# A change to a kernel

A Trainium2 kernel in raw Bass. Each change is traced through the code before it is run; then its result is given, and at the end why.

## The inputs

The reference program's inputs, by name, type and shape:

~~~text
x: float32 [64, 128, 128]
adj: float32 [64, 128, 128]
L0_gnn_W: float32 [128, 128]
L0_gnn_a: float32 [256]
L1_gnn_W: float32 [128, 128]
L1_gnn_a: float32 [256]
L2_gnn_W_l: float32 [128, 128]
L2_gnn_W_r: float32 [128, 128]
L2_gnn_w_attn: float32 [16]
L3_gnn_widths: float32 [20]
L3_gnn_offsets: float32 [20]
L3_gnn_w_in2f: float32 [128, 128]
L3_gnn_fw1: float32 [20, 128]
L3_gnn_fb1: float32 [128]
L3_gnn_fw2: float32 [128, 128]
L3_gnn_fb2: float32 [128]
L3_gnn_ow1: float32 [128, 128]
L3_gnn_ob1: float32 [128]
L3_gnn_ow2: float32 [128, 128]
L3_gnn_ob2: float32 [128]
~~~

## The kernel

This version passes the check below. Parts that the changes do not touch are left out, as marked.

~~~python
import math
from contextlib import ExitStack
import concourse.bass as bass
from concourse import mybir
FP32 = mybir.dt.float32
BF16 = mybir.dt.bfloat16
I32 = mybir.dt.int32
ALU = mybir.AluOpType
ACT = mybir.ActivationFunctionType
X = mybir.AxisListType.X
B = 64
N = 128
F = 128
H = 8
FH = F // H
R = 20
SLOPE = 0.2
EPS = 1e-5
LOG2 = math.log(2.0)
CUTOFF = 5.0
CUT0 = 1.0
CUT1 = 0.5 * (math.cos(math.pi / CUTOFF) + 1.0)
QUAD = 4
QUADS = B // QUAD
MASKED = 1.0e30
ROUNDER = 1.5 * 2.0 ** 23
RING = 4
STEPS = 8
LAST_STAGE = 4
X3_KEPT = 16 + 16 * B // 2
HE = 2 * FH
TILES = 16
DVE_TILES = [9] * STEPS
ACT_TILES = [1] * STEPS
class Item:
    def __init__(self, turn, offset, body=RING, total=B):
        self.turn, self.offset, self.body, self.total = turn, offset, body, total
        self.static = isinstance(turn, int)
        self.slot4, self.slot2 = offset % 4, offset % 2
    def there(self):
        return not self.static or 0 <= self.body * self.turn + self.offset < self.total
    def count(self, per_item=1, plus=0):
        return (self.body * per_item) * self.turn + (per_item * self.offset + plus)
    def loads(self, slots=RING):
        return (16 * self.body // slots) * self.turn + 16 * (self.offset // slots + 1)
    def columns(self, width=F):
        start = (self.body * width) * self.turn + width * self.offset
        return slice(start, start + width) if self.static else bass.ds(start, width)
    def pick(self, array):
        if self.static:
            return array[self.body * self.turn + self.offset]
        return array[bass.ds(self.body * self.turn + self.offset, 1)].rearrange("a n f -> (a n) f")
class Chain:
    def __init__(self, semaphore, names, turns):
        self.semaphore, self.names, self.turns = semaphore, names.split(), turns
    def after(self, name, outer, turn=0):
        stages = len(self.names)
        index = 0 if name == "start" else self.names.index(name) + 1
        return (stages * self.turns + 1) * outer + stages * turn + (index + 1)
GRAPH_STAGES = """
# ... lines 61 to 70 left out
PAIR_STAGES = "added lrelu summed kept"
ROW_STAGES = """
    offset squares exponents rest radial hidden bias abs exp ln softplus ssp filter
    size cosine raised cut weighed messages kept"""
def wait(engine, semaphore, value, most=None):
    if isinstance(value, int):
        if value <= 0:
            return
        if most is not None:
            value = min(value, most)
    engine.wait_ge(semaphore, value)
def build(nc, x, adj, W0, a0, W1, a1, W_l, W_r, w_attn, widths, offsets, w_in2f, fw1, fb1, fw2, fb2,
          ow1, ob1, ow2, ob2, ident_in, heads_in, out):
    ctx = ExitStack()
    with ctx:
        def sb(name, shape, dt=FP32):
            return ctx.enter_context(nc.sbuf_tensor(name, shape, dt))
        def sem(name):
            return ctx.enter_context(nc.semaphore(name))
        ident = sb("ident", [N, N])
        heads = sb("heads", [F, H])
        raw = sb("raw", [F, 8, F])
# ... lines 93 to 99 left out
        wlT = sb("wlT", [F, F])
        wrT = sb("wrT", [F, F])
        wrnT = sb("wrnT", [F, F])
        sgn = sb("sgn", [F, 4])
        sgn8 = sb("sgn8", [F, H])
        ssum = sb("ssum", [F, 4, 32])
        slin = sb("slin", [F, 16, H])
        rows = sb("rows", [N, H, 16, H], BF16)
        win = sb("win", [F, F])
        w1f = sb("w1f", [R, F])
        w2f = sb("w2f", [F, F])
        ow1s = sb("ow1s", [F, F])
        ow2s = sb("ow2s", [F, F])
# ... lines 113 to 133 left out
        relu1 = sb("relu1", [N, 2, N])
        max1 = sb("max1", [N, 2, N])
        dif1 = sb("dif1", [N, 2, N])
# ... lines 137 to 142 left out
        x2T = sb("x2T", [F, 2, N])
        gl = sb("gl", [F, 2, N])
        gr = sb("gr", [F, 2, N])
        ngr = sb("ngr", [F, 2, N])
        grx = sb("grx", [N, 2, H, HE])
        Z = sb("Z", [F, 2, 4, TILES, N])
        maskb = sb("maskb", [N, 2, N], BF16)
        negmax = sb("negmax", [N, 2, 8])
        prob2 = sb("prob2", [N, 2, 4, N])
        pT = sb("pT", [N, 4, 4, 2, 32])
        sT2 = sb("sT2", [N, 2, 2 * N])
        att2 = sb("att2", [N, 2, H, FH])
        act2 = sb("act2", [N, 2, F])
# ... lines 156 to 167 left out
        bank = [ctx.enter_context(nc.psum_tensor(f"bank{i}", [128, 512], FP32)) for i in range(8)]
        X0, X1, X2, T = bank[0], bank[1], bank[2], bank[3]
        GL = bank[4:6]
        E = bank[6:8]
        s_w = sem("weights_loaded")
        s_ones = sem("ones_set")
        s_own = sem("vector_own_order")
        s_wT = sem("w0_w1_transposed")
        s_wTC = sem("w0_w1_transposed_copied")
        s_wa = sem("w_times_a")
        s_scl = sem("w_l_w_r_scaled")
        s_wlr = sem("w_l_w_r_transposed")
        s_rade = sem("radial_exponents")
        s_rad = sem("radial_values")
        s_hid = sem("filter_hidden")
        s_row = sem("output_row")
        s_hidb = sem("filter_hidden_bias")
        s_soft = sem("filter_softplus")
        s_ssp = sem("filter_ssp")
# ... lines 187 to 210 left out
        s_p1 = sem("projected1")
        s_mx1 = sem("smax_done")
        s_h1 = sem("h1_copied")
        s_u1 = sem("relu1_done")
        s_m1 = sem("max1_done")
        s_d1 = sem("dif1_done")
        s_e1 = sem("prob1_done")
        s_at1 = sem("attended1")
        s_nb1 = sem("nbr1_copied")
        s_rs1 = sem("recip1")
        s_mix1 = sem("mix1_done")
        s_act1 = sem("act1_done")
        s_sm1 = sem("sum1_done")
# ... lines 224 to 229 left out
        s_x2C = sem("x2T_copied")
        s_p2 = sem("projected2")
        s_gl = sem("gl_copied")
        s_gr = sem("gr_copied")
        s_ngr = sem("ngr_copied")
        s_grx = sem("grx_copied")
        s_mb = sem("mask_bias")
        s_zv = sem("tiles_vector")
        s_za = sem("tiles_scalar")
        s_zp = sem("tiles_pool")
        s_zu = sem("tiles_summed")
        s_sc = sem("scores_done")
        s_mx2 = sem("max2_done")
# ... lines 243 to 283 left out
        def last(k):
            return space[:, k * 4 * QUAD * N:(k + 1) * 4 * QUAD * N].rearrange("p (a n) -> p a n", a=4)
        absz, expz, lnz, ssp, res, fin = (last(k) for k in range(6))
        mom = sb("mom", [N, 4, QUAD, 16])
        block = ctx.enter_context(nc.Block())
        def bcast(ap, shape):
            return ap.to_broadcast(shape)
        hidden = [X0, X1, GL[0], GL[1]]
        outs = [X2, T, E[0], E[1]]
        def in_last_phase(engine, period):
            for turn in range(2):
                for u in range(4):
                    period(turn, u)
            with engine.Fori(2, QUADS // 4) as turn:
                for u in range(4):
                    period(turn, u)
            for u in range(5):
                period(QUADS // 4, u)
        def fours_of(turn, u):
            return (Item(turn, u - k, 4, QUADS) for k in range(6))
        def last_phase_sync(sp):
            def period(turn, u):
                a, b, c, d, e, f = fours_of(turn, u)
                if f.there():
                    source = fin[:, f.slot4, :].rearrange("p (g f) -> p g f", g=QUAD)
                    if f.static:
                        first = QUAD * (4 * f.turn + f.offset)
                        to = out[first:first + QUAD]
                    else:
                        to = out[bass.ds(QUAD * 4 * f.turn + QUAD * f.offset, QUAD)]
                    wait(sp, s_by, f.count(plus=1))
                    sp.dma_start(to.rearrange("g n f -> n g f"), source).then_inc(s_store[f.slot4], 16)
# ... lines 316 to 322 left out
            def period(turn, u):
                a, b, c, d, e, f = fours_of(turn, u)
                if a.there():
                    mm(hidden[a.slot4][:, :], ow1s[:, :], agg_all[:, a.columns(QUAD * N)], start=True, stop=True)\
                        .then_inc(s_bz, 1)
                if c.there():
                    wait(pe, s_bmx, c.count(plus=1))
                    for g in range(QUAD):
                        ins = mm(outs[c.slot4][:, g * F:(g + 1) * F], ssp[:, c.slot4, g * N:(g + 1) * N], ow2s[:, :],
                                 start=True, stop=True)
                    ins.then_inc(s_bo, 1)
            in_last_phase(pe, period)
        def last_phase_scalar(act):
            A = nc.scalar.activation
            nc.scalar.preload_act_table_set("natural_log_exp_and_others")
            def period(turn, u):
                a, b, c, d, e, f = fours_of(turn, u)
                def normed(groups):
                    for g in groups:
                        ins = A(fin[:, f.slot4, g * F:(g + 1) * F], res[:, f.slot4, g * F:(g + 1) * F], ACT.Identity,
                                scale=mom[:, f.slot4, g, 9:10], bias=mom[:, f.slot4, g, 10:11])
                    return ins
                if b.there():
                    wait(act, s_bz, b.count(plus=1))
                    wait(act, s_zu, B * STEPS)
                    A(absz[:, b.slot4, :], hidden[b.slot4][:, :], ACT.Abs, bias=vec[:, 6:7]).then_inc(s_ba, 1)
                if f.there():
                    wait(act, s_bnb, f.count(plus=1))
                    wait(act, s_store[f.slot4], f.loads(4))
                    normed((0,))
                if b.there():
                    wait(act, s_ba, b.count(plus=1))
                    A(expz[:, b.slot4, :], absz[:, b.slot4, :], ACT.Exp, scale=-1.0).then_inc(s_be, 1)
                if f.there():
                    normed((1,))
                if b.there():
                    wait(act, s_be, b.count(plus=1))
                    A(lnz[:, b.slot4, :], expz[:, b.slot4, :], ACT.Ln, bias=1.0).then_inc(s_bl, 1)
                if f.there():
                    normed((2, 3)).then_inc(s_by, 1)
            in_last_phase(act, period)
        def last_phase_vector(dve):
            V = nc.vector
            dve.wait_ge(s_x3k[0], X3_KEPT)
            dve.wait_ge(s_x3k[1], X3_KEPT)
            def period(turn, u):
                a, b, c, d, e, f = fours_of(turn, u)
                if c.there():
                    wait(dve, s_bl, c.count(plus=1))
                    V.scalar_tensor_tensor(ssp[:, c.slot4, :], hidden[c.slot4][:, :], vec[:, 8:9], lnz[:, c.slot4, :],
                                           ALU.max, ALU.add).then_inc(s_bmx, 1)
                if d.there():
                    wait(dve, s_bo, d.count(plus=1))
                    wait(dve, s_xr, d.count(plus=1))
                    wait(dve, s_by, d.count(plus=-3))
                    V.tensor_tensor(res[:, d.slot4, :], outs[d.slot4][:, :], x3_all[:, d.columns(QUAD * F)],
                                    ALU.add).then_inc(s_br, 1)
                    wait(dve, s_br, d.count(plus=1))
                    for g in range(QUAD):
                        ins = V.bn_stats(mom[:, d.slot4, g, 0:6], res[:, d.slot4, g * F:(g + 1) * F])
                    ins.then_inc(s_bs, 1)
                    wait(dve, s_bs, d.count(plus=1))
                if e.there():
                    wait(dve, s_brd, e.count(plus=1))
                    V.scalar_tensor_tensor(mom[:, e.slot4, :, 10], mom[:, e.slot4, :, 6], -1.0,
                                           mom[:, e.slot4, :, 9], ALU.mult, ALU.mult).then_inc(s_bnb, 1)
                if d.there():
                    for g in range(QUAD):
                        ins = V.bn_aggr(mom[:, d.slot4, g, 6:8], mom[:, d.slot4, g, 0:6])
                    ins.then_inc(s_bv, 1)
            in_last_phase(dve, period)
        def last_phase_pool(pool):
            G = nc.gpsimd
            pool.wait_ge(s_x3k[0], X3_KEPT)
            pool.wait_ge(s_x3k[1], X3_KEPT)
            def period(turn, u):
                a, b, c, d, e, f = fours_of(turn, u)
                if b.there():
                    kept = x3_all[:, b.columns(QUAD * F)].rearrange("p (g f) -> p g f", g=QUAD)
                    G.tensor_tensor(kept, kept, bcast(rowb[:, :].rearrange("p (k f) -> p k f", k=1), [N, QUAD, F]),
                                    ALU.add).then_inc(s_xr, 1)
                if d.there():
                    wait(pool, s_bv, d.count(plus=1))
                    G.tensor_tensor(mom[:, d.slot4, :, 8], mom[:, d.slot4, :, 7], epses[:, :], ALU.add)\
                        .then_inc(s_bve, 1)
                    wait(pool, s_bve, d.count(plus=1))
                    G.tensor_tensor(mom[:, d.slot4, :, 9], mom[:, d.slot4, :, 8], halves[:, :], ALU.pow)\
                        .then_inc(s_brd, 1)
# ... lines 411 to 422 left out
        def room(cols):
            used[0] += cols
            assert used[0] <= 2 * 4 * TILES * N
            return space[:, used[0] - cols:used[0]]
# ... lines 427 to 441 left out
        def four(ap):
            return ap.rearrange("p (q j) -> p q j", j=N)
# ... lines 444 to 520 left out
        def general_scalar(act):
            A = nc.scalar.activation
# ... lines 523 to 554 left out
                    act.wait_ge(rows3.semaphore, rows3.after("rest", g, i))
# ... lines 556 to 572 left out
        def general_pool(pool):
            G = nc.gpsimd
            done = graph.semaphore
            with pool.Fori(0, B) as g:
                for layer in range(4):
                    pool.wait_ge(done, graph.after(f"var{layer}", g))
                    G.tensor_tensor(g_small[:, 10:11], g_small[:, 9:10], epses[:, 0:1], ALU.add).then_inc(done, 1)
                    pool.wait_ge(done, graph.after(f"vareps{layer}", g))
                    G.tensor_tensor(g_small[:, 11:12], g_small[:, 10:11], halves[:, 0:1], ALU.pow).then_inc(done, 1)
        def general_vector(dve):
            V = nc.vector
            done = graph.semaphore
            def normalize(g, layer):
                dve.wait_ge(done, graph.after(f"added{layer}", g))
                V.bn_stats(g_small[:, 2:8], g_sum).then_inc(done, 1)
                dve.wait_ge(done, graph.after(f"moments{layer}", g))
                dve.sem_inc(done, 1)
                V.bn_aggr(g_small[:, 8:10], g_small[:, 2:8]).then_inc(done, 1)
                dve.wait_ge(done, graph.after(f"rstd{layer}", g))
                V.tensor_scalar(g_x[layer + 1], g_sum, g_small[:, 8:9], g_small[:, 11:12],
                                ALU.subtract, ALU.mult).then_inc(done, 1)
# ... lines 594 to 727 left out
        def find_verdict(dve):
            V = nc.vector
# ... lines 730 to 742 left out
        def sum_verdict(pe):
            pe.wait_ge(s_verdict, 2)
            nc.tensor.matmul(X0[0:1, 0:3], ones[:, 0:1], verdict[:, 3:6], start=True, stop=True).then_inc(s_vsum, 1)
        def where_needed(engine, general):
            engine.wait_ge(s_flag, 1)
            count = engine.value_load(flag[0:1, 0:1])
            with engine.If(count > 0):
                general(engine)
        LOADS = 0
# ... lines 752 to 765 left out
        LOADS = len(weights)
        def load_first(sp, g):
            wait(sp, s_sm0, g.count(plus=-3), B)
            sp.dma_start(xin[:, g.slot4, :], g.pick(x)).then_inc(s_x[g.slot4], 16)
            wait(sp, s_ck, g.count(plus=-3), B)
            wait(sp, s_xaT, g.count(plus=-3), B)
            sp.dma_start(adj_a[:, g.slot4, :], g.pick(adj)).then_inc(s_aa[g.slot4], 16)
        @block.sync
        def _(sp):
# ... lines 775 to 781 left out
            def period(fours, u):
                g = Item(fours, u)
                if g.there():
                    load_first(sp, g)
                g = Item(fours, u - 1)
                if g.there():
                    wait(sp, s_x3T, g.count(plus=-2))
                    sp.dma_start(adj_b[:, g.slot4, :], g.pick(adj)).then_inc(s_ab[g.slot4], 16)
                g = Item(fours, u - 4)
                if g.there():
                    wait(sp, s_x3, g.count(plus=1))
                    sp.dma_start(x3_all[:, g.columns()], x3[:, g.slot2, :]).then_inc(s_x3k[g.slot2], 16)
# ... lines 794 to 805 left out
        def _(pe):
            mm = nc.tensor.matmul
            pe.wait_ge(s_w, 16 * LOADS)
            nc.tensor.transpose(X0[:, 0:F], w0x[:, 0:F], ident[:, :])
            nc.tensor.transpose(X0[:, F:2 * F], w1x[:, 0:F], ident[:, :]).then_inc(s_wT, 1)
            pe.wait_ge(s_wTC, 1)
            mm(X1[:, 0:2], raw[:, 2, :], vec[:, 0:2], start=True, stop=True)
            mm(X1[:, 2:4], raw[:, 3, :], vec[:, 2:4], start=True, stop=True).then_inc(s_wa, 1)
            pe.wait_ge(s_scl, 1)
            nc.tensor.transpose(X2[:, 0:F], raw[:, 4, :], ident[:, :])
            nc.tensor.transpose(X2[:, F:2 * F], raw[:, 5, :], ident[:, :])
            nc.tensor.transpose(X2[:, 2 * F:3 * F], raw[:, 1, :], ident[:, :]).then_inc(s_wlr, 1)
            pe.wait_ge(s_rad, 1)
            pe.wait_ge(s_ones, 1)
            mm(T[:, 0:2], w1f[:, :], radial[:, 6:8], start=True, stop=True)
            mm(T[0:1, F:2 * F], ones[:, 0:1], ow2s[:, :], start=True, stop=True).then_inc(s_hid, 1)
            pe.wait_ge(s_row, 1)
            mm(X1[:, 0:F], act1[:, 0, :], ow2s[:, :], start=True, stop=False)
            mm(X1[:, 0:F], ones[0:1, :], brow[0:1, 0, :], start=False, stop=True).then_inc(s_row, 1)
            pe.wait_ge(s_ssp, 1)
            mm(T[:, 2:4], w2f[:, :], filt[:, 6:8], start=True, stop=True).then_inc(s_fil, 1)
            pe.wait_ge(s_ready, 1)
            def pair_sums(g, step):
                half, t = step // 4, step % 4
                wait(pe, s_zv, g.count(STEPS, step + 1))
                wait(pe, s_za, g.count(STEPS, step + 1))
                wait(pe, s_zp, g.count(STEPS, step + 1))
                if t == 0:
                    wait(pe, s_e2, g.count(2, half - 1))
                for c in range(4):
                    last = mm(E[half][32 * c:32 * c + 32, :], ssum[:, t, :],
                              Z[:, half, t, 4 * c:4 * c + 4, :].rearrange("p q j -> p (q j)"),
                              start=(t == 0), stop=False, skip_group_check=True)
                last.then_inc(s_zu, 1)
            def finish_scores(g, half):
                if half == 0:
                    wait(pe, s_mb, g.count(plus=1))
                mm(E[half][:, :].rearrange("p (q j) -> p q j", q=4), slin[:, :, :].rearrange("p m h -> p (m h)"),
                   bcast(gl[:, g.slot2:g.slot2 + 1, :], [F, 4, N]), start=False, stop=False, skip_group_check=True)
                for q in range(4):
                    last = mm(E[half][:, q * N:(q + 1) * N],
                              rows[:, half * 4 + q, :, :].rearrange("p m h -> p (m h)"), maskb[:, g.slot2, :],
                              start=False, stop=(q == 3), skip_group_check=True)
                last.then_inc(s_sc, 1)
            def transpose_probs(g, half):
                wait(pe, s_e2, g.count(2, half + 1))
                wait(pe, s_pC, g.count(2, half))
                for q in range(4):
                    last = nc.tensor.transpose(T[:, q * N:(q + 1) * N], prob2[:, half, q, :], ident[:, :])
                last.then_inc(s_pT, 1)
            def period(fours, u):
                a, b, c, d, e = (Item(fours, u - k) for k in range(5))
                if a.there():
# ... lines 859 to 861 left out
                    nc.tensor.transpose(X0[:, 0:N], xin[:, a.slot4, :], ident[:, :])
                    nc.tensor.transpose(X0[:, N:2 * N], adj_a[:, a.slot4, :], ident[:, :]).then_inc(s_xaT, 1)
                if e.there():
                    wait(pe, s_x3, e.count(plus=1))
                    pe.wait_ge(s_ab[e.slot4], e.loads())
                    wait(pe, s_mx1, e.count(plus=4), B)
                    nc.tensor.transpose(X2[:, 0:N], x3[:, e.slot2, :], ident[:, :])
                    nc.tensor.transpose(X2[:, N:2 * N], adj_b[:, e.slot4, :], ident[:, :]).then_inc(s_x3T, 1)
                if d.there():
                    pair_sums(d, 7)
# ... lines 872 to 912 left out
                if b.there():
                    wait(pe, s_x2, b.count(plus=1))
                    wait(pe, s_sm0, b.count(plus=2), B)
                    nc.tensor.transpose(X0[:, 0:N], x2[:, b.slot4, :], ident[:, :]).then_inc(s_x2T, 1)
                if c.there():
                    finish_scores(c, 0)
# ... lines 919 to 924 left out
                if a.there():
                    wait(pe, s_x1, a.count(plus=1))
                    wait(pe, s_mix1, a.count())
                    nc.tensor.transpose(X1[:, 0:N], x1[:, a.slot2, :], ident[:, :]).then_inc(s_x1T, 1)
                if c.there():
                    pair_sums(c, 4)
                if b.there():
                    wait(pe, s_x2C, b.count(plus=1))
                    wait(pe, s_zv, b.count(STEPS, -STEPS))
                    mm(GL[b.slot2][:, 0:N], wlT[:, :], x2T[:, b.slot2, :], start=True, stop=True)
                    mm(X0[:, 0:N], wrT[:, :], x2T[:, b.slot2, :], start=True, stop=True)
                    mm(X0[:, N:2 * N], x2T[:, b.slot2, :], wrnT[:, :], start=True, stop=True).then_inc(s_p2, 1)
                if a.there():
                    wait(pe, s_x1C, a.count(plus=1))
                    mm(X1[:, 0:F + 1], x1T[:, a.slot2, :], w1x[:, :], start=True, stop=True)
                    mm(X1[:, 256:384], src1[:, :], x1T[:, a.slot2, :], start=True, stop=True)
                    wait(pe, s_nm2, a.count(plus=-2))
# ... lines 942 to 958 left out
        def _(act):
            A = nc.scalar.activation
# ... lines 961 to 966 left out
            act.wait_ge(s_soft, 1)
            A(filt[:, 2:4], filt[:, 2:4], ACT.Exp, scale=-1.0).then_inc(s_soft, 1)
            act.wait_ge(s_soft, 2)
            A(filt[:, 4:6], filt[:, 2:4], ACT.Ln, bias=1.0).then_inc(s_soft, 1)
            act.wait_ge(s_ready, 1)
            nc.scalar.preload_act_table_set("exp_and_others")
            def tiles(g, step):
                half, t = step // 4, step % 4
                wait(act, s_zu, g.count(STEPS, step + 1 - STEPS))
                for k in range(DVE_TILES[step], DVE_TILES[step] + ACT_TILES[step]):
                    i = 8 * k + step
                    A(Z[:, half, t, k, :], gl[:, g.slot2, :], ACT.Relu, bias=gr[:, g.slot2, i:i + 1])
            def finish_tiles(g, step):
                half, t = step // 4, step % 4
                first = DVE_TILES[step] + ACT_TILES[step]
                wait(act, s_zp, g.count(STEPS, step + 1))
                A(Z[:, half, t, first:TILES, :], Z[:, half, t, first:TILES, :], ACT.Relu).then_inc(s_za, 1)
            def exps(g, half):
                wait(act, s_mx2, g.count(2, half + 1))
                wait(act, s_pT, g.count(2, half - 1))
                for q in range(4):
                    ins = A(prob2[:, half, q, :], E[half][:, q * N:(q + 1) * N], ACT.Exp,
                            bias=negmax[:, g.slot2, half * 4 + q:half * 4 + q + 1])
                ins.then_inc(s_e2, 1)
            def copy_probs(g, half):
                wait(act, s_pT, g.count(2, half + 1))
                wait(act, s_at2, g.count())
                A(pT[:, :, :, half, :].rearrange("p c q k -> p q c k"),
                  T[:, :].rearrange("p (q c k) -> p q c k", q=4, c=4), ACT.Copy).then_inc(s_pC, 1)
            def period(fours, u):
                a, b, c, d, e = (Item(fours, u - k) for k in range(5))
# ... lines 998 to 1007 left out
                    wait(act, s_at1, a.count(plus=-1))
                    A(xa[:, a.slot2, 0:N], X0[:, 0:N], ACT.Copy)
                    A(xa[:, a.slot2, N:2 * N], X0[:, N:2 * N], ACT.Copy,
                      accum_out=deg_all[:, a.columns(1)]).then_inc(s_xaC, 1)
                if b.there():
                    wait(act, s_d1, b.count(plus=1))
                    A(prob1[:, b.slot2, :], dif1[:, b.slot2, :], ACT.Exp, scale=1.0 - SLOPE,
                      bias=small[:, b.slot2, 23:24]).then_inc(s_e1, 1)
                if e.there():
                    wait(act, s_x3T, e.count(plus=2))
                    A(xa3[:, e.slot2, 0:2 * N], X2[:, 0:2 * N], ACT.Copy).then_inc(s_x3C, 1)
                if on:
                    finish_tiles(c, 0)
                    tiles(c, 1)
                if a.there():
                    wait(act, s_p0, a.count(plus=1))
                    A(h0[:, a.slot2, 1:F + 2], X0[:, 0:F + 1], ACT.Copy).then_inc(s_h0, 1)
                if b.there():
                    wait(act, s_at1, b.count(plus=1))
                    A(nbr1[:, b.slot2, :], X1[:, 256:384], ACT.Copy).then_inc(s_nb1, 1)
                if a.there():
                    wait(act, s_h0, a.count(plus=1))
                    A(tanh0[:, a.slot2, :], X0[:, 256:384], ACT.Tanh,
                      bias=h0[:, a.slot2, F + 1:F + 2]).then_inc(s_th, 1)
                if e.there():
                    wait(act, s_y3, e.count(plus=1))
                    A(y3[:, e.slot2, :], X2[:, 0:F], ACT.Copy).then_inc(s_y3C, 1)
                if a.there():
                    wait(act, s_th, a.count(plus=1))
# ... lines 1037 to 1040 left out
                if e.there():
                    wait(act, s_ag3, e.count(plus=1))
                    A(ysum[:, e.slot2, :], X2[:, 256:257], ACT.Copy, scale=filt[:, 8:9]).then_inc(s_ys, 1)
                if d.there():
                    exps(d, 1)
# ... lines 1046 to 1057 left out
                if d.there():
                    wait(act, s_sT2, d.count(plus=1))
                    A(sT2[:, d.slot2, :], X2[:, 0:2 * N], ACT.Copy).then_inc(s_sT2C, 1)
                if on:
                    finish_tiles(c, 4)
                    tiles(c, 5)
                if b.there():
                    wait(act, s_x2T, b.count(plus=1))
                    A(x2T[:, b.slot2, :], X0[:, 0:N], ACT.Copy).then_inc(s_x2C, 1)
                if on:
                    finish_tiles(c, 5)
                    tiles(c, 6)
                if a.there():
                    wait(act, s_x1T, a.count(plus=1))
                    A(x1T[:, a.slot2, :], X1[:, 0:N], ACT.Copy).then_inc(s_x1C, 1)
                if on:
                    finish_tiles(c, 6)
                    tiles(c, 7)
                if a.there():
                    wait(act, s_p1, a.count(plus=1))
                    A(h1[:, a.slot2, 1:F + 2], X1[:, 0:F + 1], ACT.Copy).then_inc(s_h1, 1)
                if c.there():
                    exps(c, 0)
                if a.there():
                    wait(act, s_h1, a.count(plus=1))
                    A(relu1[:, a.slot2, :], X1[:, 256:384], ACT.Relu,
                      bias=h1[:, a.slot2, F + 1:F + 2]).then_inc(s_u1, 1)
                if b.there():
                    wait(act, s_p2, b.count(plus=1))
                    wait(act, s_sc, b.count(2, -2))
                    wait(act, s_zp, b.count(STEPS, -STEPS))
                    wait(act, s_zv, b.count(STEPS, -STEPS))
                    wait(act, s_at2, b.count(plus=-1))
                    A(gl[:, b.slot2, :], GL[b.slot2][:, 0:N], ACT.Copy).then_inc(s_gl, 1)
                    A(gr[:, b.slot2, :], X0[:, 0:N], ACT.Copy).then_inc(s_gr, 1)
                    A(ngr[:, b.slot2, :], X0[:, 0:N], ACT.Copy, scale=-1.0).then_inc(s_ngr, 1)
                    A(grx[:, b.slot2, :, 0:FH], X0[:, N:2 * N].rearrange("p (h f) -> p h f", h=H),
                      ACT.Copy).then_inc(s_grx, 1)
                if a.there():
                    wait(act, s_mx1, a.count(plus=1))
                    A(max1[:, a.slot2, :], X1[:, 256:384], ACT.Relu,
                      bias=small[:, a.slot2, 20:21]).then_inc(s_m1, 1)
                if c.there():
                    copy_probs(c, 0)
# ... lines 1102 to 1111 left out
        def _(dve):
            V = nc.vector
            V.memset(ones[:, :], 1.0).then_inc(s_ones, 1)
            for k in range(2):
                V.memset(h0[:, k, 0:1], 1.0)
                V.memset(h1[:, k, 0:1], 1.0)
                V.memset(grx[:, k, :, FH:HE], 1.0)
                V.memset(xa3[:, k, 2 * N:2 * N + 1], 1.0)
            V.memset(ssum[:, :, :], 0.0).then_inc(s_ones, 1)
            dve.wait_ge(s_w, 16 * LOADS)
            dve.wait_ge(s_wT, 1)
            V.tensor_copy(raw[:, 2:4, :].rearrange("p k f -> p (k f)"), X0[:, 0:2 * F]).then_inc(s_wTC, 1)
            V.tensor_scalar(sgn[:, 0:1], vec[:, 7:8], 0.0, None, ALU.is_gt)
            V.tensor_scalar(sgn[:, 1:2], vec[:, 7:8], 0.0, None, ALU.is_lt).then_inc(s_own, 1)
            dve.wait_ge(s_own, 1)
            V.tensor_tensor(sgn[:, 2:3], sgn[:, 0:1], sgn[:, 1:2], ALU.subtract).then_inc(s_own, 1)
            dve.wait_ge(s_own, 2)
            V.scalar_tensor_tensor(sgn[:, 3:4], sgn[:, 2:3], 1.0 - SLOPE, vec[:, 7:8], ALU.mult, ALU.mult)\
                .then_inc(s_own, 1)
            dve.wait_ge(s_own, 3)
            V.tensor_scalar(raw[:, 4, :], raw[:, 0, :], sgn[:, 3:4], None, ALU.mult)
            V.tensor_scalar(raw[:, 5, :], raw[:, 1, :], sgn[:, 3:4], None, ALU.mult).then_inc(s_scl, 1)
            V.tensor_scalar(sgn8[:, :], heads[:, :], sgn[:, 2:3], None, ALU.mult).then_inc(s_own, 1)
            dve.wait_ge(s_own, 4)
            dve.wait_ge(s_ones, 2)
            for t in range(4):
                V.tensor_copy(ssum[:, t, t * H:(t + 1) * H], sgn8[:, :])
            for m in range(16):
                V.tensor_scalar(slin[:, m, :], sgn8[:, :], SLOPE / (1.0 - SLOPE), None, ALU.mult)
            for half in range(2):
                for q in range(4):
                    picked = ident[:, :].rearrange("p (c q a t k) -> p c q a t k", c=4, q=4, a=2, k=1)[:, :, q, half]
                    V.tensor_copy(rows[:, half * 4 + q, :, :].rearrange("p (c t) h -> p c t h", c=4),
                                  bcast(picked, [N, 4, 4, H]))
            dve.wait_ge(s_wa, 1)
# ... lines 1147 to 1151 left out
            V.tensor_copy(src1[:, :], bcast(wcol[:, 2:3], [F, N]))
            V.tensor_copy(dst1[:, :], bcast(wcol[:, 3:4], [F, N]))
            dve.wait_ge(s_wlr, 1)
            V.tensor_copy(wlT[:, :], X2[:, 0:F])
            V.tensor_copy(wrT[:, :], X2[:, F:2 * F])
            V.tensor_copy(wrnT[:, :], X2[:, 2 * F:3 * F])
            V.tensor_tensor(radial[:, 2:3], radial[:, 0:1], radial[:, 0:1], ALU.mult)
            V.tensor_scalar(radial[:, 4:5], radial[:, 1:2], -1.0, None, ALU.mult).then_inc(s_own, 1)
            dve.wait_ge(s_own, 6)
            V.reciprocal(radial[:, 3:4], radial[:, 2:3])
            V.tensor_scalar(radial[:, 5:6], radial[:, 4:5], 1.0, None, ALU.add).then_inc(s_own, 1)
            dve.wait_ge(s_own, 7)
            V.tensor_tensor(radial[:, 4:6], radial[:, 4:6], radial[:, 4:6], ALU.mult).then_inc(s_own, 1)
# ... lines 1165 to 1167 left out
            dve.wait_ge(s_hid, 1)
            V.tensor_scalar(filt[:, 0:2], T[:, 0:2], vec[:, 4:5], None, ALU.add).then_inc(s_hidb, 1)
            V.scalar_tensor_tensor(brow[0:1, 0, :], T[0:1, F:2 * F], -LOG2, brow[0:1, 1, :], ALU.mult, ALU.add)
            V.tensor_scalar(vec[:, 8:9], vec[:, 6:7], -1.0, None, ALU.mult)
            V.tensor_copy(act1[:, 0, :], bcast(vec[:, 6:7], [F, N])).then_inc(s_row, 1)
            dve.wait_ge(s_row, 2)
            V.tensor_copy(rowb[:, :], X1[:, 0:F])
            dve.wait_ge(s_soft, 3)
            V.scalar_tensor_tensor(filt[:, 6:8], filt[:, 0:2], 0.0, filt[:, 4:6], ALU.max, ALU.add).then_inc(s_own, 1)
            dve.wait_ge(s_own, 9)
            V.tensor_scalar(filt[:, 6:8], filt[:, 6:8], -LOG2, None, ALU.add).then_inc(s_ssp, 1)
            dve.wait_ge(s_fil, 1)
            V.tensor_scalar(filt[:, 8:9], T[:, 2:3], vec[:, 5:6], CUT0, ALU.add, ALU.mult)
            V.tensor_scalar(filt[:, 10:11], T[:, 3:4], vec[:, 5:6], CUT1, ALU.add, ALU.mult).then_inc(s_own, 1)
            dve.wait_ge(s_own, 10)
            V.tensor_tensor(filt[:, 9:10], filt[:, 10:11], filt[:, 8:9], ALU.subtract).then_inc(s_ready, 1)
            dve.wait_ge(s_ready, 1)
            def tiles(g, step):
                half, t = step // 4, step % 4
                count = DVE_TILES[step]
                wait(dve, s_zu, g.count(STEPS, step + 1 - STEPS))
                minus_gr = ngr[:, g.slot2, :].rearrange("p (i s) -> p i s", s=8)[:, 0:count, step:step + 1]
                V.tensor_tensor(Z[:, half, t, 0:count, :],
                                bcast(GL[g.slot2][:, 0:N].rearrange("p (a j) -> p a j", a=1), [F, count, N]),
                                bcast(minus_gr, [F, count, N]), ALU.max).then_inc(s_zv, 1)
            def moments(g, data, at, s_data, s_stats):
                wait(dve, s_data, g.count(plus=1))
                V.bn_stats(small[:, g.slot2, at:at + 6], data).then_inc(s_stats, 1)
            def variance(g, at, s_var):
                V.bn_aggr(small[:, g.slot2, at + 6:at + 8], small[:, g.slot2, at:at + 6]).then_inc(s_var, 1)
            def period(fours, u):
# ... lines 1199 to 1253 left out
                if a.there():
                    wait(dve, s_rd0, a.count(plus=1))
                    V.tensor_scalar(x1[:, a.slot2, :], sum0[:, a.slot2, :], small[:, a.slot2, 6:7],
                                    small[:, a.slot2, 9:10], ALU.subtract, ALU.mult).then_inc(s_x1, 1)
                if on:
                    tiles(c, 5)
# ... lines 1260 to 1277 left out
                if on:
                    wait(dve, s_sc, c.count(2, 1))
                    V.tensor_reduce(negmax[:, c.slot2, 0:4], E[0][:, :].rearrange("p (q j) -> p q j", q=4), X, ALU.max,
                                    negate=True).then_inc(s_mx2, 1)
# ... lines 1282 to 1285 left out
                if a.there():
                    wait(dve, s_p1, a.count(plus=1))
                    V.tensor_reduce(small[:, a.slot2, 20:21], X2[:, 384:512], X, ALU.max).then_inc(s_mx1, 1)
                if on:
                    tiles(c, 7)
                if d.there():
                    wait(dve, s_rd2, d.count(plus=1))
                    wait(dve, s_x3k[d.slot2], d.loads(2))
                    V.tensor_scalar(x3[:, d.slot2, :], sum2[:, d.slot2, :], small[:, d.slot2, 54:55],
                                    small[:, d.slot2, 57:58], ALU.subtract, ALU.mult).then_inc(s_x3, 1)
                if a.there():
                    wait(dve, s_u1, a.count(plus=1))
                    wait(dve, s_m1, a.count(plus=1))
                    V.tensor_scalar(small[:, a.slot2, 23:24], h1[:, a.slot2, F + 1:F + 2], small[:, a.slot2, 20:21],
                                    SLOPE, ALU.subtract, ALU.mult)
                    V.tensor_tensor(dif1[:, a.slot2, :], relu1[:, a.slot2, :], max1[:, a.slot2, :], ALU.subtract)\
                        .then_inc(s_d1, 1)
            for u in range(RING):
                period(0, u)
            with dve.Fori(1, B // RING) as fours:
                for u in range(RING):
                    period(fours, u)
            for u in range(LAST_STAGE):
# ... lines 1309 to 1313 left out
        def _(pool):
            G = nc.gpsimd
            G.memset(epses[:, :], EPS)
            G.memset(halves[:, :], -0.5).then_inc(s_cst, 1)
            pool.wait_ge(s_cst, 1)
            def tiles(g, step):
                half, t = step // 4, step % 4
                first = DVE_TILES[step] + ACT_TILES[step]
                wait(pool, s_zu, g.count(STEPS, step + 1 - STEPS))
                minus_gr = ngr[:, g.slot2, :].rearrange("p (i s) -> p i s", s=8)[:, first:TILES, step:step + 1]
                G.tensor_tensor(Z[:, half, t, first:TILES, :], bcast(gl[:, g.slot2:g.slot2 + 1, :], [F, TILES - first, N]),
                                bcast(minus_gr, [F, TILES - first, N]), ALU.subtract).then_inc(s_zp, 1)
            def rstd(g, at, s_var, s_eps, s_rstd):
                wait(pool, s_var, g.count(plus=1))
                G.tensor_tensor(small[:, g.slot2, at + 8:at + 9], small[:, g.slot2, at + 7:at + 8], epses[:, 0:1],
                                ALU.add).then_inc(s_eps, 1)
                wait(pool, s_eps, g.count(plus=1))
                G.tensor_tensor(small[:, g.slot2, at + 9:at + 10], small[:, g.slot2, at + 8:at + 9], halves[:, 0:1],
                                ALU.pow).then_inc(s_rstd, 1)
            def period(fours, u):
                a, b, c, d, e = (Item(fours, u - k) for k in range(5))
                on = c.there()
                if on:
                    wait(pool, s_gl, c.count(plus=1))
                    wait(pool, s_ngr, c.count(plus=1))
                    for step in range(4):
                        tiles(c, step)
                if c.there():
                    pool.wait_ge(s_ab[c.slot4], c.loads())
                    wait(pool, s_sc, c.count(2, -2))
                if a.there():
                    wait(pool, s_e0, a.count(plus=1))
                    wait(pool, s_at0, a.count(plus=-1))
                    G.tensor_tensor(prob0[:, a.slot2, :], exp0[:, a.slot2, :], xa[:, a.slot2, N:2 * N], ALU.mult)\
                        .then_inc(s_pr0, 1)
                if c.there():
                    G.tensor_scalar(maskb[:, c.slot2, :], adj_b[:, c.slot4, :], MASKED, -MASKED, ALU.mult, ALU.add)\
                        .then_inc(s_mb, 1)
                if b.there():
                    rstd(b, 32, s_ag1, s_ve1, s_rd1)
                if on:
                    tiles(c, 4)
                if a.there():
                    rstd(a, 0, s_ag0, s_ve0, s_rd0)
                if on:
                    tiles(c, 5)
                    tiles(c, 6)
                if d.there():
                    rstd(d, 48, s_ag2, s_ve2, s_rd2)
                if on:
                    tiles(c, 7)
            for u in range(RING):
                period(0, u)
            with pool.Fori(1, B // RING) as fours:
                for u in range(RING):
                    period(fours, u)
            for u in range(LAST_STAGE):
                period(B // RING, u)
            last_phase_pool(pool)
            where_needed(pool, general_pool)
_INS = ["x", "adj", "L0_gnn_W", "L0_gnn_a", "L1_gnn_W", "L1_gnn_a", "L2_gnn_W_l", "L2_gnn_W_r", "L2_gnn_w_attn",
        "L3_gnn_widths", "L3_gnn_offsets", "L3_gnn_w_in2f", "L3_gnn_fw1", "L3_gnn_fb1", "L3_gnn_fw2", "L3_gnn_fb2",
        "L3_gnn_ow1", "L3_gnn_ob1", "L3_gnn_ow2", "L3_gnn_ob2"]
def kernel(**inputs):
# ... lines 1378 to 1387 left out
    for name, a in arrays.items():
        args.append(nc.dram_tensor(name, a.shape, _mybir.dt.from_np(a.dtype), kind="ExternalInput").ap())
    out = nc.dram_tensor("out_dram", (B, N, F), FP32, kind="ExternalOutput").ap()
# ... lines 1391 to 1394 left out
~~~

## The check

Each version is built for the chip and then run in the instruction-level simulator with its race detector on. The run must end, and the outputs must be finite and agree with the reference within bounds. A version can fail by a data race, a semaphore race, a deadlock, NaN or inf, wrong values, a read of memory that it has not written, or a refusal by the build. The simulator fills memory that was never written with NaN and refuses most reads of bytes that still belong to an earlier tile.

## Change 1, to the kernel above

~~~diff
--- before.py
+++ after.py
@@ -103,7 +103,9 @@
         sgn = sb("sgn", [F, 4])
         sgn8 = sb("sgn8", [F, H])
         ssum = sb("ssum", [F, 4, 32])
-        slin = sb("slin", [F, 16, H])
+        quarter = sb("quarter", [F, 4, 32])
+        wlin = sb("wlin", [F, N])
+        pick = sb("pick", [N, 16, H], BF16)
         rows = sb("rows", [N, H, 16, H], BF16)
         win = sb("win", [F, F])
         w1f = sb("w1f", [R, F])
@@ -146,6 +148,9 @@
         ngr = sb("ngr", [F, 2, N])
         grx = sb("grx", [N, 2, H, HE])
         Z = sb("Z", [F, 2, 4, TILES, N])
+        lin = sb("lin", [N, 2, N])
+        rest = sb("rest", [N, 2, N])
+        parts = sb("parts", [N, 2, N], BF16)
         maskb = sb("maskb", [N, 2, N], BF16)
         negmax = sb("negmax", [N, 2, 8])
         prob2 = sb("prob2", [N, 2, 4, N])
@@ -177,6 +182,7 @@
         s_wa = sem("w_times_a")
         s_scl = sem("w_l_w_r_scaled")
         s_wlr = sem("w_l_w_r_transposed")
+        s_qr = sem("quarter_signs_placed")
         s_rade = sem("radial_exponents")
         s_rad = sem("radial_values")
         s_hid = sem("filter_hidden")
@@ -214,6 +220,7 @@
         s_u1 = sem("relu1_done")
         s_m1 = sem("max1_done")
         s_d1 = sem("dif1_done")
+        s_dt1 = sem("target_dif1_done")
         s_e1 = sem("prob1_done")
         s_at1 = sem("attended1")
         s_nb1 = sem("nbr1_copied")
@@ -233,6 +240,10 @@
         s_gr = sem("gr_copied")
         s_ngr = sem("ngr_copied")
         s_grx = sem("grx_copied")
+        s_hi = sem("first_part")
+        s_rest = sem("less_first_part")
+        s_mid = sem("second_part")
+        s_lo = sem("third_part")
         s_mb = sem("mask_bias")
         s_zv = sem("tiles_vector")
         s_za = sem("tiles_scalar")
@@ -814,7 +825,10 @@
             pe.wait_ge(s_scl, 1)
             nc.tensor.transpose(X2[:, 0:F], raw[:, 4, :], ident[:, :])
             nc.tensor.transpose(X2[:, F:2 * F], raw[:, 5, :], ident[:, :])
-            nc.tensor.transpose(X2[:, 2 * F:3 * F], raw[:, 1, :], ident[:, :]).then_inc(s_wlr, 1)
+            nc.tensor.transpose(X2[:, 2 * F:3 * F], raw[:, 1, :], ident[:, :])
+            pe.wait_ge(s_qr, 1)
+            mm(X2[:, 3 * F:4 * F], raw[:, 4, :], quarter[:, :, :].rearrange("p k h -> p (k h)"), start=True, stop=True)\
+                .then_inc(s_wlr, 1)
             pe.wait_ge(s_rad, 1)
             pe.wait_ge(s_ones, 1)
             mm(T[:, 0:2], w1f[:, :], radial[:, 6:8], start=True, stop=True)
@@ -840,8 +854,9 @@
             def finish_scores(g, half):
                 if half == 0:
                     wait(pe, s_mb, g.count(plus=1))
-                mm(E[half][:, :].rearrange("p (q j) -> p q j", q=4), slin[:, :, :].rearrange("p m h -> p (m h)"),
-                   bcast(gl[:, g.slot2:g.slot2 + 1, :], [F, 4, N]), start=False, stop=False, skip_group_check=True)
+                    wait(pe, s_lo, g.count(plus=1))
+                mm(E[half][:, :].rearrange("p (q j) -> p q j", q=4), pick[:, :, :].rearrange("p m h -> p (m h)"),
+                   bcast(parts[:, g.slot2:g.slot2 + 1, :], [N, 4, N]), start=False, stop=False, skip_group_check=True)
                 for q in range(4):
                     last = mm(E[half][:, q * N:(q + 1) * N],
                               rows[:, half * 4 + q, :, :].rearrange("p m h -> p (m h)"), maskb[:, g.slot2, :],
@@ -932,6 +947,7 @@
                     wait(pe, s_x2C, b.count(plus=1))
                     wait(pe, s_zv, b.count(STEPS, -STEPS))
                     mm(GL[b.slot2][:, 0:N], wlT[:, :], x2T[:, b.slot2, :], start=True, stop=True)
+                    mm(GL[b.slot2][:, N:2 * N], wlin[:, :], x2T[:, b.slot2, :], start=True, stop=True)
                     mm(X0[:, 0:N], wrT[:, :], x2T[:, b.slot2, :], start=True, stop=True)
                     mm(X0[:, N:2 * N], x2T[:, b.slot2, :], wrnT[:, :], start=True, stop=True).then_inc(s_p2, 1)
                 if a.there():
@@ -1011,6 +1027,7 @@
                       accum_out=deg_all[:, a.columns(1)]).then_inc(s_xaC, 1)
                 if b.there():
                     wait(act, s_d1, b.count(plus=1))
+                    wait(act, s_dt1, b.count(plus=1))
                     A(prob1[:, b.slot2, :], dif1[:, b.slot2, :], ACT.Exp, scale=1.0 - SLOPE,
                       bias=small[:, b.slot2, 23:24]).then_inc(s_e1, 1)
                 if e.there():
@@ -1088,6 +1105,7 @@
                     wait(act, s_zp, b.count(STEPS, -STEPS))
                     wait(act, s_zv, b.count(STEPS, -STEPS))
                     wait(act, s_at2, b.count(plus=-1))
+                    A(lin[:, b.slot2, :], GL[b.slot2][:, N:2 * N], ACT.Copy)
                     A(gl[:, b.slot2, :], GL[b.slot2][:, 0:N], ACT.Copy).then_inc(s_gl, 1)
                     A(gr[:, b.slot2, :], X0[:, 0:N], ACT.Copy).then_inc(s_gr, 1)
                     A(ngr[:, b.slot2, :], X0[:, 0:N], ACT.Copy, scale=-1.0).then_inc(s_ngr, 1)
@@ -1117,6 +1135,8 @@
                 V.memset(h1[:, k, 0:1], 1.0)
                 V.memset(grx[:, k, :, FH:HE], 1.0)
                 V.memset(xa3[:, k, 2 * N:2 * N + 1], 1.0)
+            V.memset(quarter[:, :, :], 0.0)
+            V.memset(pick[:, :, :], 0.0)
             V.memset(ssum[:, :, :], 0.0).then_inc(s_ones, 1)
             dve.wait_ge(s_w, 16 * LOADS)
             dve.wait_ge(s_wT, 1)
@@ -1136,8 +1156,12 @@
             dve.wait_ge(s_ones, 2)
             for t in range(4):
                 V.tensor_copy(ssum[:, t, t * H:(t + 1) * H], sgn8[:, :])
-            for m in range(16):
-                V.tensor_scalar(slin[:, m, :], sgn8[:, :], SLOPE / (1.0 - SLOPE), None, ALU.mult)
+            for k in range(3):
+                block = slice(32 * k, 32 * k + H)
+                V.tensor_copy(pick[block, :, :],
+                              bcast(ident[block, block].rearrange("p (m h) -> p m h", m=1), [H, 16, H]))
+                ins = V.tensor_scalar(quarter[:, k, 0:H], sgn8[:, :], SLOPE / (1.0 - SLOPE), None, ALU.mult)
+            ins.then_inc(s_qr, 1)
             for half in range(2):
                 for q in range(4):
                     picked = ident[:, :].rearrange("p (c q a t k) -> p c q a t k", c=4, q=4, a=2, k=1)[:, :, q, half]
@@ -1155,6 +1179,7 @@
             V.tensor_copy(wlT[:, :], X2[:, 0:F])
             V.tensor_copy(wrT[:, :], X2[:, F:2 * F])
             V.tensor_copy(wrnT[:, :], X2[:, 2 * F:3 * F])
+            V.tensor_copy(wlin[:, :], X2[:, 3 * F:4 * F])
             V.tensor_tensor(radial[:, 2:3], radial[:, 0:1], radial[:, 0:1], ALU.mult)
             V.tensor_scalar(radial[:, 4:5], radial[:, 1:2], -1.0, None, ALU.mult).then_inc(s_own, 1)
             dve.wait_ge(s_own, 6)
@@ -1294,12 +1319,10 @@
                     V.tensor_scalar(x3[:, d.slot2, :], sum2[:, d.slot2, :], small[:, d.slot2, 54:55],
                                     small[:, d.slot2, 57:58], ALU.subtract, ALU.mult).then_inc(s_x3, 1)
                 if a.there():
-                    wait(dve, s_u1, a.count(plus=1))
-                    wait(dve, s_m1, a.count(plus=1))
+                    wait(dve, s_h1, a.count(plus=1))
+                    wait(dve, s_mx1, a.count(plus=1))
                     V.tensor_scalar(small[:, a.slot2, 23:24], h1[:, a.slot2, F + 1:F + 2], small[:, a.slot2, 20:21],
-                                    SLOPE, ALU.subtract, ALU.mult)
-                    V.tensor_tensor(dif1[:, a.slot2, :], relu1[:, a.slot2, :], max1[:, a.slot2, :], ALU.subtract)\
-                        .then_inc(s_d1, 1)
+                                    SLOPE, ALU.subtract, ALU.mult).then_inc(s_dt1, 1)
             for u in range(RING):
                 period(0, u)
             with dve.Fori(1, B // RING) as fours:
@@ -1336,8 +1359,21 @@
                 if on:
                     wait(pool, s_gl, c.count(plus=1))
                     wait(pool, s_ngr, c.count(plus=1))
-                    for step in range(4):
-                        tiles(c, step)
+                    part, left = parts[:, c.slot2, :], rest[:, c.slot2, :]
+                    wait(pool, s_sc, c.count(2, -2))
+                    tiles(c, 0)
+                    G.tensor_scalar(part, lin[:, c.slot2, :], 1.0, 0.0, ALU.mult, ALU.add).then_inc(s_hi, 1)
+                    wait(pool, s_hi, c.count(plus=1))
+                    tiles(c, 1)
+                    G.tensor_tensor(left, lin[:, c.slot2, :], part, ALU.subtract).then_inc(s_rest, 1)
+                    wait(pool, s_rest, c.count(plus=1))
+                    tiles(c, 2)
+                    for block in (slice(32, 64), slice(64, 128)):
+                        ins = G.tensor_scalar(part[block], left[block], 1.0, 0.0, ALU.mult, ALU.add)
+                    ins.then_inc(s_mid, 1)
+                    wait(pool, s_mid, c.count(plus=1))
+                    tiles(c, 3)
+                    G.tensor_tensor(part[64:128], left[64:128], part[64:128], ALU.subtract).then_inc(s_lo, 1)
                 if c.there():
                     pool.wait_ge(s_ab[c.slot4], c.loads())
                     wait(pool, s_sc, c.count(2, -2))
@@ -1362,6 +1398,11 @@
                     rstd(d, 48, s_ag2, s_ve2, s_rd2)
                 if on:
                     tiles(c, 7)
+                if a.there():
+                    wait(pool, s_u1, a.count(plus=1))
+                    wait(pool, s_m1, a.count(plus=1))
+                    G.tensor_tensor(dif1[:, a.slot2, :], relu1[:, a.slot2, :], max1[:, a.slot2, :], ALU.subtract)\
+                        .then_inc(s_d1, 1)
             for u in range(RING):
                 period(0, u)
             with pool.Fori(1, B // RING) as fours:
~~~

### Trace

1. Hunks in order.
- `slin` goes. New SBUF: `quarter` [128,4,32] fp32, `wlin` [128,128] fp32, `pick` [128,16,8] bf16.
- New `lin`, `rest` fp32 and `parts` bf16, each [128,2,128].
- New semaphores `s_qr`, `s_dt1`, `s_hi`, `s_rest`, `s_mid`, `s_lo`.
- PE prologue: a matmul into `X2[:, 384:512]` behind `s_qr` now carries `s_wlr`.
- `finish_scores`: waits `s_lo`; uses `pick` and `parts` in place of `slin` and `gl`.
- PE period: new matmul into `GL[slot][:, 128:256]`.
- ACT: `prob1` also waits `s_dt1`.
- ACT: new copy `lin` from `GL`, no increment.
- DVE prologue: memsets of `quarter` and `pick`, their fills, `s_qr`, copy of `wlin`.
- DVE period: waits `s_u1`, `s_m1` replaced by `s_h1`, `s_mx1`; `dif1` removed; `s_dt1`.
- Pool: `lin` split into `parts` between `tiles(c, 0..3)`.
- Pool: `dif1` computed at the period's end.

2. Space. New bytes per partition are 512+512+256+1024+1024+512 = 3840, less 512 for `slin`: +3328. Lines 113 to 167 are partly left out, so the total cannot be formed. Six semaphores are added; the full count is also left out.

3. Prologue order. The memsets precede `V.memset(ssum...).then_inc(s_ones, 1)`, and the fills follow `dve.wait_ge(s_ones, 2)`. The Trainium skill, "PSUM — Partial Sum Buffer", states that the VectorE and ScalarE queues are strict FIFO and that an increment attached to an instruction fires on its completion. The wait stands between memsets and fills. `sgn8` is behind `s_own` 4; `ident` behind `s_w`. Partition blocks start at 0, 32, 64, the same on both sides. Is there a cycle? DVE raises `s_qr` before it waits on `s_wa` and `s_wlr`; PE raises `s_wa` before waiting on `s_qr`. No cycle. The `start=True` matmul clears bits in `X2`, not data, so the three transposes survive. `wlin` is copied behind `s_wlr` 1 and before `s_ready`, which PE awaits. `pick` is covered by `s_ready` too.

4. Values. Old term at partition 8m+h: Σ_f c·sgn8[f,h]·gl[f,j], c = 0.25. From `wlT` = transpose of `raw4`, gl[f,j] = Σ_i raw4[f,i]·x2T[i,j]. New: wlin[i, 32k+h] = Σ_f raw4[f,i]·quarter[f,k,h], so lin[32k+h, j] is the old term for k = 0,1,2, and zero elsewhere. Pool: part = bf16(lin) on all rows; left = lin − part; rows 32:128 become bf16(left); rows 64:128 become bf16(left − mid). Rows h, 32+h, 64+h hold hi, mid, lo. `pick[32k+h, m, h']` = δ(h,h'), zero elsewhere. The product gives hi+mid+lo at partition 8m+h', about 24 bits. Unpicked rows are finite zeros. Both operands are bf16, as `rows` and `maskb` are. Pool ranges: 32 partitions from 32, 64 from 64; inputs share a start partition; no PSUM operand on Pool.

5. `GL` bank, new write. PE waits `s_zv >= 8b−8`: graphs up to b−2 have finished their DVE reads of this slot. ACT's `lin` read of b−2 precedes `s_gl`; Pool waits `s_gl` before `tiles`, PE awaits `s_zp` in `pair_sums(b−2, ...)`, earlier in its stream. Ordered. `s_p2` sits on the last matmul; matmuls complete in program order.

6. `GL` bank, new ACT read against DVE `tiles` of the same graph. The `lin` copy is placed before the `gl` copy, so `s_gl` follows both. The waits DVE makes before `tiles(c, 0)` are in lines 1199 to 1253, left out. The printed DVE `tiles` reads `ngr`, written two instructions after `gl` on the FIFO queue, so the dependency on `ngr` also lies after `lin`. DVE meanwhile reads the other slot's bank.

7. `lin` write-after-read. ACT for b waits `s_zp >= 8b−8`. For b=2: 8, tile 7 of graph 0. Pool's last read of `lin(0)` raises `s_rest`, awaited before `tiles(c, 2)`, well before tile 7. For b=63: 496, graph 61 done. Pool's read waits `s_gl >= c+1`.

8. `parts` and `rest`. Write of graph c waits `s_sc >= 2c−2`: c=0,1 give −2 and 0, skipped; c=2 gives 2, both halves of graph 0; c=63 gives 124, graph 61. In the loop c starts at 2, value 2, not negative. `s_sc` sits on the last matmul of `finish_scores`, after the `parts` read. Could this earlier wait deadlock? Half 1 of c−2 follows `pair_sums(d, 7)` in PE's previous period and needs only Pool work of earlier periods. Each Pool step waits on its predecessor: `s_hi`, `s_rest`, `s_mid` at c+1. The block 32:64 write has no increment of its own; the next write touches 64:128, so each Q7 core serves its own partitions. The Trainium skill, "GPSIMD Engine Reference", warns that consecutive Pool instructions are no barrier across cores, but completion needs all eight cores, each taking instructions in turn; `s_mid` on the second therefore covers the first. `rest(c)` overwrites what the `s_lo` instruction of c−2 read; `s_sc >= 2c−2` descends from PE's wait on `s_lo(c−2)`. PE half 1 follows half 0's wait in PE's stream.

9. `dif1` on Pool. Reads wait `s_u1`, `s_m1` at a+1. Must the write of a follow ACT's `prob1(a−2)` read? ACT issues `prob1(a−2)` one period before `relu1(a)`, whose completion raises `s_u1`; FIFO on ACT, with `relu1(a)` many waited instructions later. Must `relu1(a)` follow Pool's read for a−2? ACT waited `s_d1 >= a−1` for `prob1(a−2)` earlier. Counts: one `s_d1` per graph, 0..63; the tail has no `a`, and b=63 needs 64. Met. Does holding Pool on `s_m1` deadlock? ACT up to `max1(a)` needs Pool tiles 0..6 of c and earlier graphs, all issued before the wait; `s_mx1` comes from DVE before its tile 7. `exps(c, 0)` needs `s_lo`, `s_mb`, both earlier on Pool.

10. Removed DVE waits `s_u1`, `s_m1`. Column 23 reads `h1` (`s_h1`) and column 20 (`s_mx1`, own write, awaited). Overwrite of column 23 against `prob1(a−2)`: `s_h1(a)` comes from ACT a period later. ACT reads it behind `s_dt1`. What did `s_m1` also order? DVE's rewrite of column 20 for a+2 against `max1(a)`: that waits `s_p1(a+2)`, which follows `s_x1C(a+2)` on ACT, after `max1(a)`. PE's `X1` overwrite by the transpose of a+1 waits `s_mix1`; the earlier `X1` write, signalled by `s_at1(a)`, consumes `prob1(a)`, issued on ACT after `max1(a)`. That matmul's waits are left out. DVE's read of `h1(a)` is covered, since ACT waits `s_dt1(a)` before `h1(a+2)`.

11. Forecast. No printed access is left unordered, values match, and no cycle appears. The riskiest new accesses are Pool's writes to `parts`, closed by `wait(pool, s_sc, c.count(2, -2))` and `wait(pe, s_lo, ...)`, and the incrementless `lin` copy, closed by `s_gl`. The unformed SBUF total is the remaining risk. A pass is expected.

Verdict before the run: it passes the check (chance of passing: 72 in 100).

### Result

The version failed with a data race.

~~~text
RaceCondition: Serialization hazard (Pool instruction with Q7 core 2 reading SBUF partitions 32-47 then Pool instruction with Q7 core 0 reading SBUF partitions 32-47): the earlier instruction is Pool instruction #22 and engine Pool is only synchronized with Pool instructions through #21 when the current instruction issues; two Q7 cores both reading, or both writing, the same 16 SBUF partitions at the same time can corrupt data and hang the Pool engine (seen on trn2 hardware). Make the Pool engine wait for the earlier instruction's completion before it issues the current one.
Earlier instruction:
I-4488 :  PL TensorTensor wait:S[less_first_part]>=1 out=[dt.float32@Z_set+5376:[[16384, 128], [1, 768]]] in=[dt.float32@gl_set:[[256, 128], [0, 6], [1, 128]], dt.float32@ngr_set+82:[[256, 128], [8, 6], [0, 128]]] op=AluOpType.subtract  update:S[tiles_pool]++1
Current instruction:
I-4489 :  PL TensorScalarPtr out=[dt.bfloat16@parts_set+8192:[[256, 32], [1, 128]]] in=[dt.float32@rest_set+8192:[[256, 32], [1, 128]], 1, 0] op0=AluOpType.mult reverse0=False op1=AluOpType.add reverse1=False apply_transpose=False is_tensor_scalar_addr=False is_scalar_tensor_tensor=False is_tensor_tensor_scan=False negate_second_output=False 
~~~

## Trying a fix

The message sets `I-4488`, Pool instruction #22, the `tiles(c, 2)` subtract over 128 partitions, against `I-4489`, the `part[block]` rounding whose operands start at partition 32. A Pool instruction's Q7 cores count from its start partition: core 2 reads partitions 32-47 for #22, core 0 for `I-4489`. `wait(pool, s_rest, ...)` precedes #22, so Pool is synchronized only through #21. The change's loop `for block in (slice(32, 64), slice(64, 128)):` sets it off, and step 8's claim that each core serves its own partitions fails. The repair must await the full-width instruction before each partial group, and the partial group before the next full-width one. The same slip follows `tiles(c, 3)`, before the `s_lo` subtract at 64, and after that subtract, before `prob0` or `maskb`. `s_mid` already guards `tiles(c, 3)`. Waits at these three places keep the interleaving; `s_zp` stands at 8c+3 and 8c+4.

~~~diff
--- before.py
+++ after.py
@@ -1369,4 +1369,5 @@
                     wait(pool, s_rest, c.count(plus=1))
                     tiles(c, 2)
+                    wait(pool, s_zp, c.count(STEPS, 3))
                     for block in (slice(32, 64), slice(64, 128)):
                         ins = G.tensor_scalar(part[block], left[block], 1.0, 0.0, ALU.mult, ALU.add)
@@ -1374,5 +1375,7 @@
                     wait(pool, s_mid, c.count(plus=1))
                     tiles(c, 3)
+                    wait(pool, s_zp, c.count(STEPS, 4))
                     G.tensor_tensor(part[64:128], left[64:128], part[64:128], ALU.subtract).then_inc(s_lo, 1)
+                    wait(pool, s_lo, c.count(plus=1))
                 if c.there():
                     pool.wait_ge(s_ab[c.slot4], c.loads())
~~~

Each switch between full-width and partial Pool instructions now has a completion wait in between. The two rounding blocks touch disjoint partitions, so they need none between them. Every new wait names a count that Pool's own already issued instructions reach, so no cycle arises, and no memory is added. The remaining risk is a fault the first message hid, in the moved `dif1` or in an order that rested on left-out lines. A pass is likely. Chance of passing: 84 in 100.

The patched version passed the check.

The run confirms that with all three waits the build and the race detector accept the order; it tested neither the two added behind `tiles(c, 3)` and the `s_lo` subtract alone nor, not being on a chip, the hardware. The patch cures the fault and keeps the whole change. It gives up the overlap of Q7 cores across the three guarded pairs of Pool instructions. The printed code shows no further place to mend.

## Why change 1 failed

The rule comes from the message: two Pool instructions whose different Q7 cores read, or write, the same 16 partitions must have a completion wait or an explicit drain between them, even when their tensors differ. Before the change, the printed Pool instructions all started at partition 0, so each core kept to its own partitions and no such wait was needed.

The message reports corruption and hangs on trn2 hardware.

The trace in hindsight. Step 8 went wrong: "the next write touches 64:128, so each Q7 core serves its own partitions." It took the core-to-partition map as fixed, whatever partition an instruction starts at. It also compared the slice only with the instruction after it and with data producers, not with the `tiles` call before it. Step 4 noted "32 partitions from 32, 64 from 64" and checked legality only.

The printed code showed the warning sign: these were the only printed Pool instructions not starting at partition 0, two of them directly behind a `tiles` call with no wait on `s_zp` between.

Step 8's claim that `s_mid` covers the first block write does not need that map: it rests on completion by all eight cores, each taking instructions in turn. The patched version still relies on it and passes. Step 11's "No printed access is left unordered" is false. The counts in steps 2, 7 and 8 recount correctly.

To carry over. When a change adds a Pool instruction on a partition slice that does not start at 0, check that a completion wait or an explicit drain separates it from each Pool instruction, before or after it, that starts at another partition, where the two both read, or both write, any of those partitions, even when they use other tensors.
